# Attention head: start-up reworked (bias loads on another queue, the z0 precompute overlapped with the main loop) and the chunk turn done as a TensorE transpose

A Trainium2 kernel in raw Bass, reviewed for correctness before it was run.

## The reference

~~~python
import numpy as np
import jax
import jax.numpy as jnp
def _softmax(x, axis=-1):
    return jax.nn.softmax(x, axis=axis)
def _gelu(x):
    return jax.nn.gelu(x, approximate=True)
def _silu(x):
    return jax.nn.silu(x)
def _sigmoid(x):
    return jax.nn.sigmoid(x)
def _layernorm(x, axis=-1, eps=1e-5):
    m = jnp.mean(x, axis=axis, keepdims=True)
    v = jnp.var(x, axis=axis, keepdims=True)
    return (x - m) / jnp.sqrt(v + eps)
def _scatter_add(tgt, idx, src, axis=0):
    return tgt.at[idx].add(src)
def _segment_sum(src, seg, n):
    return jax.ops.segment_sum(src, seg, n)
kernel_name = 'mk_rec_standalone_d1_rec_9885f0'
def setup_inputs(seed: int = 0):
    np.random.seed(seed)
    _w = jnp.asarray
    def _rec_inputs():
        import jax
        import jax.numpy as jnp
        _rk = jax.random.key(seed)
        r_inputs = -8.4926e-05 + 0.999906 * jax.random.normal(jax.random.fold_in(_rk, 1), (4096, 201, 64), jnp.float32)
        return r_inputs
    r_inputs = _rec_inputs()
    def _L0_rec_setup():
        import jax, jax.numpy as jnp
        import numpy as np
        BN_EPS = 0.001
        NEG_SLOPE = 0.0003
        def _bn(x, gamma, beta, mean, var):
            return (x - mean) * jax.lax.rsqrt(var + BN_EPS) * gamma + beta
        key = jax.random.key(seed)
        ks = jax.random.split(key, 24)
        B, T, D = (4096, 200, 64)
        s = lambda fan_in: 1.0 / np.sqrt(fan_in)
        return {'inputs': jax.random.normal(ks[0], (B, T + 1, D), dtype=jnp.float32), 'att_bn_gamma': jax.random.uniform(ks[1], (3 * D,), dtype=jnp.float32, minval=0.5, maxval=1.5), 'att_bn_beta': jax.random.normal(ks[2], (3 * D,), dtype=jnp.float32) * 0.1, 'att_bn_mean': jax.random.normal(ks[3], (3 * D,), dtype=jnp.float32) * 0.1, 'att_bn_var': jax.random.uniform(ks[4], (3 * D,), dtype=jnp.float32, minval=0.5, maxval=1.5), 'att_W1': jax.random.normal(ks[5], (3 * D, 128), dtype=jnp.float32) * s(3 * D), 'att_b1': jnp.zeros((128,), jnp.float32), 'att_W2': jax.random.normal(ks[6], (128, 64), dtype=jnp.float32) * s(128), 'att_b2': jnp.zeros((64,), jnp.float32), 'att_W3': jax.random.normal(ks[7], (64, 1), dtype=jnp.float32) * s(64), 'att_b3': jnp.zeros((1,), jnp.float32), 'din_bn_gamma': jax.random.uniform(ks[8], (2 * D,), dtype=jnp.float32, minval=0.5, maxval=1.5), 'din_bn_beta': jax.random.normal(ks[9], (2 * D,), dtype=jnp.float32) * 0.1, 'din_bn_mean': jax.random.normal(ks[10], (2 * D,), dtype=jnp.float32) * 0.1, 'din_bn_var': jax.random.uniform(ks[11], (2 * D,), dtype=jnp.float32, minval=0.5, maxval=1.5), 'din_W1': jax.random.normal(ks[12], (2 * D, 200), dtype=jnp.float32) * s(2 * D), 'din_b1': jnp.zeros((200,), jnp.float32), 'din_W2': jax.random.normal(ks[13], (200, 80), dtype=jnp.float32) * s(200), 'din_b2': jnp.zeros((80,), jnp.float32), 'f_W': jax.random.normal(ks[14], (80, 1), dtype=jnp.float32) * s(80), 'f_b': jnp.zeros((1,), jnp.float32)}
    _L0_rec_all = _L0_rec_setup()
    _L0_rec_in = {k: v for k, v in _L0_rec_all.items() if k in ('att_bn_gamma', 'att_bn_beta', 'att_bn_mean', 'att_bn_var', 'att_W1', 'att_b1', 'att_W2', 'att_b2', 'att_W3', 'att_b3', 'din_bn_gamma', 'din_bn_beta', 'din_bn_mean', 'din_bn_var', 'din_W1', 'din_b1', 'din_W2', 'din_b2', 'f_W', 'f_b', )}
    del _L0_rec_all
    return {
        "r_inputs": r_inputs,
        "L0_rec_att_bn_gamma": _L0_rec_in["att_bn_gamma"],
        "L0_rec_att_bn_beta": _L0_rec_in["att_bn_beta"],
        "L0_rec_att_bn_mean": _L0_rec_in["att_bn_mean"],
        "L0_rec_att_bn_var": _L0_rec_in["att_bn_var"],
        "L0_rec_att_W1": _L0_rec_in["att_W1"],
        "L0_rec_att_b1": _L0_rec_in["att_b1"],
        "L0_rec_att_W2": _L0_rec_in["att_W2"],
        "L0_rec_att_b2": _L0_rec_in["att_b2"],
        "L0_rec_att_W3": _L0_rec_in["att_W3"],
        "L0_rec_att_b3": _L0_rec_in["att_b3"],
        "L0_rec_din_bn_gamma": _L0_rec_in["din_bn_gamma"],
        "L0_rec_din_bn_beta": _L0_rec_in["din_bn_beta"],
        "L0_rec_din_bn_mean": _L0_rec_in["din_bn_mean"],
        "L0_rec_din_bn_var": _L0_rec_in["din_bn_var"],
        "L0_rec_din_W1": _L0_rec_in["din_W1"],
        "L0_rec_din_b1": _L0_rec_in["din_b1"],
        "L0_rec_din_W2": _L0_rec_in["din_W2"],
        "L0_rec_din_b2": _L0_rec_in["din_b2"],
        "L0_rec_f_W": _L0_rec_in["f_W"],
        "L0_rec_f_b": _L0_rec_in["f_b"],
    }
def reference(r_inputs, L0_rec_att_bn_gamma, L0_rec_att_bn_beta, L0_rec_att_bn_mean, L0_rec_att_bn_var, L0_rec_att_W1, L0_rec_att_b1, L0_rec_att_W2, L0_rec_att_b2, L0_rec_att_W3, L0_rec_att_b3, L0_rec_din_bn_gamma, L0_rec_din_bn_beta, L0_rec_din_bn_mean, L0_rec_din_bn_var, L0_rec_din_W1, L0_rec_din_b1, L0_rec_din_W2, L0_rec_din_b2, L0_rec_f_W, L0_rec_f_b):
    import jax
    import jax.numpy as jnp
    def _L0_rec_ref(inputs, att_bn_gamma, att_bn_beta, att_bn_mean, att_bn_var, att_W1, att_b1, att_W2, att_b2, att_W3, att_b3, din_bn_gamma, din_bn_beta, din_bn_mean, din_bn_var, din_W1, din_b1, din_W2, din_b2, f_W, f_b):
        import jax, jax.numpy as jnp
        import numpy as np
        BN_EPS = 0.001
        NEG_SLOPE = 0.0003
        def _bn(x, gamma, beta, mean, var):
            return (x - mean) * jax.lax.rsqrt(var + BN_EPS) * gamma + beta
        user_click = inputs[:, :-1, :]
        news = inputs[:, -1, :]
        sub = news[:, None, :] - user_click
        news_b = jnp.broadcast_to(news[:, None, :], user_click.shape)
        emb = jnp.concatenate([user_click, sub, news_b], axis=-1)
        h = _bn(emb, att_bn_gamma, att_bn_beta, att_bn_mean, att_bn_var)
        h = jax.nn.relu(jnp.einsum('btf,fh->bth', h, att_W1) + att_b1)
        h = jax.nn.relu(jnp.einsum('bth,hk->btk', h, att_W2) + att_b2)
        ai = jax.nn.sigmoid(jnp.einsum('btk,ko->bto', h, att_W3) + att_b3)
        user = jnp.sum(ai * user_click, axis=1)
        x = jnp.concatenate([user, news], axis=-1)
        x = _bn(x, din_bn_gamma, din_bn_beta, din_bn_mean, din_bn_var)
        x = x @ din_W1 + din_b1
        x = jnp.where(x > 0, x, NEG_SLOPE * x)
        x = x @ din_W2 + din_b2
        x = jnp.where(x > 0, x, NEG_SLOPE * x)
        y = jax.nn.sigmoid(x @ f_W + f_b)
        return y
    y = _L0_rec_ref(r_inputs, L0_rec_att_bn_gamma, L0_rec_att_bn_beta, L0_rec_att_bn_mean, L0_rec_att_bn_var, L0_rec_att_W1, L0_rec_att_b1, L0_rec_att_W2, L0_rec_att_b2, L0_rec_att_W3, L0_rec_att_b3, L0_rec_din_bn_gamma, L0_rec_din_bn_beta, L0_rec_din_bn_mean, L0_rec_din_bn_var, L0_rec_din_W1, L0_rec_din_b1, L0_rec_din_W2, L0_rec_din_b2, L0_rec_f_W, L0_rec_f_b)
    return y
_drawn_inputs = setup_inputs
def setup_inputs(seed=0):
    import zlib
    import numpy as np
    out = dict(_drawn_inputs(seed))
    spreads = {'L0_rec_att_b1': (0.0, 0.582),
     'L0_rec_att_b2': (0.0, 0.524),
     'L0_rec_din_b1': (0.0, 0.505),
     'L0_rec_din_b2': (0.0, 0.576)}
    factors = {'L0_rec_att_bn_beta': 3.948,
     'L0_rec_att_bn_mean': 2.919,
     'L0_rec_din_bn_beta': 4.758,
     'L0_rec_din_bn_mean': 3.979}
    for name, (base, spread) in spreads.items():
        noise = np.random.default_rng([zlib.crc32(name.encode()), seed]).standard_normal(out[name].shape)
        drawn = base * np.exp(spread * noise) if base else spread * noise
        out[name] = jnp.asarray(drawn.astype(out[name].dtype))
    for name, factor in factors.items():
        out[name] = (out[name] * factor).astype(out[name].dtype)
    return out
~~~

## The kernel before

This version passed the check below.

~~~python
from contextlib import ExitStack
import concourse.bass as bass
from concourse import mybir
ALU = mybir.AluOpType
ACT = mybir.ActivationFunctionType
AX = mybir.AxisListType
F32 = mybir.dt.float32
F32R = mybir.dt.float32r
BN_EPS = 0.001
NEG_SLOPE = 0.0003
def attention_head(
    nc: bass.Bass,
    r_inputs: bass.AP,
    att_gamma: bass.AP, att_beta: bass.AP, att_mean: bass.AP, att_var: bass.AP,
    att_W1: bass.AP, att_b1: bass.AP, att_W2: bass.AP, att_b2: bass.AP, att_W3: bass.AP, att_b3: bass.AP,
    din_gamma: bass.AP, din_beta: bass.AP, din_mean: bass.AP, din_var: bass.AP,
    din_W1: bass.AP, din_b1: bass.AP, din_W2: bass.AP, din_b2: bass.AP,
    f_W: bass.AP, f_b: bass.AP,
    out: bass.AP,
):
    B, T1, D = r_inputs.shape
    T = T1 - 1
    F1 = att_W1.shape[1]
    F2 = att_W2.shape[1]
    P = 128
    BLOCKS = B // P
    CT = 8
    HALF = CT // 2
    GC = 5
    GT = GC * CT
    GROUPS = T // GT
    CHUNKS = BLOCKS * GROUPS * GC
    CW = CT * D
    CC = CT * P
    HC = HALF * P
    BANK = 512
    ND1, ND2 = din_W1.shape[1], din_W2.shape[1]
    NH = ND1 // 2
    NB = B // BANK
    BPB = BANK // P
    assert (D, F1, F2, P * BLOCKS, GT * GROUPS) == (64, 128, 64, B, T) and GROUPS == GC == 5
    with ExitStack() as ctx:
        def sb(name, shape, dt=F32):
            return ctx.enter_context(nc.sbuf_tensor(name, shape, dt))
        def psum(name, shape):
            return ctx.enter_context(nc.psum_tensor(name, shape, F32))
        def sem(name):
            return ctx.enter_context(nc.semaphore(name))
        ps_turn = psum("ps_turn", [P, CC])
        ps_x = psum("ps_x", [P, CC])
        ps_y = psum("ps_y", [P, 2 * BANK])
        ps_z = psum("ps_z", [P, BANK])
        ps_m = psum("ps_m", [P, BANK])
        u = sb("u", [P, GROUPS, GC * CW])
        split = sb("split", [P, GC, CT, 2 * D], F32R)
        xT = sb("xT", [P, GC, CC], F32R)
        h1 = sb("h1", [P, GC, CC])
        h2 = sb("h2", [P, GC * HC])
        zS = sb("zS", [P, P])
        att = sb("att", [P, GROUPS, GT])
        prod = sb("prod", [P, GC, CW + D])
        user = sb("user", [P, BLOCKS, D])
        catT = sb("catT", [P, B])
        neg_c = sb("neg_c", [P, B])
        neg_g = sb("neg_g", [P, B])
        z0 = sb("z0", [P, BLOCKS])
        news = h1[:, 0:3, :].rearrange("p a b -> p (a b)")[:, 0:(BLOCKS + 1) * D].rearrange("p (s d) -> p s d", d=D)
        ident = sb("ident", [P, P])
        ident_r = sb("ident_r", [P, P], F32R)
        w1 = sb("w1", [P, 3, F1])
        w1a, w1b, w1c = (w1[:, j, :] for j in range(3))
        w1bs = sb("w1bs", [P, F1])
        wu = sb("wu", [P, F1])
        wu_h = sb("wu_h", [P, F1], F32R)
        wu_l = sb("wu_l", [P, F1], F32R)
        wn = sb("wn", [P, F1])
        w2 = sb("w2", [P, F2])
        w3 = sb("w3", [P, 1])
        w3_at = sb("w3_at", [P, GC, 32])
        b1c, b2c, b3c, c0 = (sb(n, [P, 1]) for n in ("b1c", "b2c", "b3c", "c0"))
        bn = sb("bn", [P, 4, 4])
        bn_v, bn_q, bn_r, bn_t, bn_s, bn_b = (sb(f"bn_{x}", [P, 4]) for x in "vqrtsb")
        wd1 = sb("wd1", [P, ND1])
        wd1s = sb("wd1s", [P, ND1])
        wd2 = sb("wd2", [NH, 2, ND2])
        fw = sb("fw", [ND2, 1])
        bd1, bd1s = sb("bd1", [NH, 2]), sb("bd1s", [NH, 2])
        bd2 = sb("bd2", [ND2, 1])
        fb = sb("fb", [P, 1])
        fw_col = sb("fw_col", [ND2, 32])
        score = u[:, 0, 0:B // 4]
        split_h_done = sem("split_h_done")
        split_done = sem("split_done")
        turn_done = sem("turn_done")
        xT_done = sem("xT_done")
        x_done = sem("x_done")
        h1_done = sem("h1_done")
        y_done = sem("y_done")
        h2_done = sem("h2_done")
        prod_done = sem("prod_done")
        part_done = sem("part_done")
        z_done = sem("z_done")
        u_loaded = sem("u_loaded")
        zS_done = sem("zS_done")
        zT_done = sem("zT_done")
        att_done = sem("att_done")
        params_loaded = sem("params_loaded")
        params2_loaded = sem("params2_loaded")
        news_loaded = sem("news_loaded")
        ident_set = sem("ident_set")
        dve_step = sem("dve_step")
        root_done = sem("root_done")
        bias_mm = sem("bias_mm")
        weights_ready = sem("weights_ready")
        pre_mm = sem("pre_mm")
        pre_out = sem("pre_out")
        negated = sem("negated")
        userT_mm = sem("userT_mm")
        userT_out = sem("userT_out")
        d1_mm, d1_sum, d1_act = sem("d1_mm"), sem("d1_sum"), sem("d1_act")
        d2_mm, d2_sum, d2_act = sem("d2_mm"), sem("d2_sum"), sem("d2_act")
        d3_mm, d3_out = sem("d3_mm"), sem("d3_out")
        stored = sem("stored")
        r_blocks = r_inputs.rearrange("(s p) t d -> s p (t d)", p=P)
        def wait(eng, sem_, n):
            if not isinstance(n, int) or n > 0:
                eng.wait_ge(sem_, n)
        def exists(k):
            return not isinstance(k, int) or 0 <= k < CHUNKS
        def back(s, g, n):
            if isinstance(g, int):
                return (s, g - n) if g >= n else (s - 1, g - n + GROUPS)
            return s, g - n
        def all_groups(eng, group):
            group(-1, GROUPS - 1)
            group(0, 0)
            group(0, 1)
            group(0, 2)
            with eng.Fori(3, GROUPS) as g:
                group(0, g)
            with eng.Fori(1, BLOCKS - 1) as s:
                group(s, 0)
                group(s, 1)
                with eng.Fori(2, GROUPS) as g:
                    group(s, g)
            group(BLOCKS - 1, 0)
            group(BLOCKS - 1, 1)
            with eng.Fori(2, GROUPS - 1) as g:
                group(BLOCKS - 1, g)
            group(BLOCKS - 1, GROUPS - 1)
            group(BLOCKS, 0)
            group(BLOCKS, 1)
        def clicks(s, g, c):
            return u[:, bass.ds(g, 1), c * CW:(c + 1) * CW].rearrange("p a (q h d) -> p h (a q) d", h=2, d=D)
        def ahead(s, g):
            if isinstance(g, int):
                return (s, g + 1) if g + 1 < GROUPS else (s + 1, 0)
            return s, (g + 1) % GROUPS
        def half_view(c, part_):
            return split[:, c, :, part_ * D:(part_ + 1) * D].rearrange("p (h q) d -> p h q d", h=2)
        PARAMS, PARAMS2 = 2 * 7 + 3, 4 + 6
        DIN_SHIFT = 8 + 4 + 2 * GC + 4 + 8
        def y_bank(c):
            return ps_y[:, (c % 2) * BANK:(c % 2 + 1) * BANK]
        def d1p(b, h):
            return (ps_turn, ps_x)[b % 2][0:NH, h * BANK:(h + 1) * BANK]
        def d2p(b):
            return ps_y[0:ND2, (b % 2) * BANK:(b % 2 + 1) * BANK]
        def d1s(b, h):
            return neg_c[0:NH, (2 * (b % 2) + h) * BANK:(2 * (b % 2) + h + 1) * BANK]
        def d1v(b, h):
            return neg_c[0:NH, (4 + 2 * (b % 2) + h) * BANK:(4 + 2 * (b % 2) + h + 1) * BANK]
        def d2s(b):
            return h1[0:ND2, 0, (b % 2) * BANK:(b % 2 + 1) * BANK]
        def d2v(b):
            return neg_g[0:ND2, b * BANK:(b + 1) * BANK]
        block = ctx.enter_context(nc.Block())
        @block.sync
        def _(sp):
            sp.dma_start(news[:, 1:, :], r_inputs[:, T, :].rearrange("(s p) d -> p s d", p=P)).then_inc(news_loaded, 16)
            sp.dma_start(news[:, 0, :], r_inputs[0:P, T, :]).then_inc(news_loaded, 16)
            def load(s, g, first):
                G = s * GROUPS + g
                src = r_blocks[bass.ds(s, 1), :, bass.ds(g * (GT * D), GT * D)].rearrange("a p n -> (a p) n")
                wait(sp, u_loaded, G * 16)
                if not first:
                    sp.wait_ge(prod_done, (G - GROUPS + 1) * GC)
                sp.dma_start(u[:, bass.ds(g, 1), :].rearrange("p a n -> p (a n)"), src).then_inc(u_loaded, 16)
            for g in range(GROUPS):
                load(0, g, True)
            with sp.Fori(1, BLOCKS) as s:
                with sp.Fori(0, GROUPS) as g:
                    load(s, g, False)
            sp.wait_ge(d3_out, NB // 4)
            out_rows = out.rearrange("(r j n) o -> j r (n o)", j=4, n=BANK)
            for j in range(4):
                sp.dma_start(out_rows[j:j + 1], score[32 * j:32 * j + 1, :].rearrange("p (r n) -> p r n", n=BANK)
                             ).then_inc(stored, 16)
            sp.wait_ge(stored, 64)
        @block.gpsimd
        def _(pool):
            def load(dst, src):
                pool.dma_start(dst, src, allow_slow_non_contiguous=True).then_inc(params2_loaded, 16)
            for i, v in enumerate((din_gamma, din_beta, din_mean, din_var)):
                load(bn[:, i, 3:4], v.rearrange("(p a) -> p a", a=1))
            load(wd1[:], din_W1)
            load(wd2[:], din_W2.rearrange("(h p) n -> p h n", p=NH))
            load(bd1[:], din_b1.rearrange("(h p) -> p h", p=NH))
            load(bd2[:], din_b2.rearrange("(p a) -> p a", a=1))
            load(fw[:], f_W)
            load(fb[:], f_b.rearrange("(p a) -> p a", a=1).to_broadcast([P, 1]))
            pool.memset(ident[:], 0.0).then_inc(ident_set, 1)
            pool.wait_ge(ident_set, 1)
            nc.gpsimd.affine_select(out=ident[:], in_=ident[:], compare_op=ALU.not_equal, fill=1.0, base=0,
                                    pattern=[[-1, P]], channel_multiplier=1).then_inc(ident_set, 1)
            def group(s, g):
                for c in range(GC):
                    k = (s * GROUPS + g) * GC + c
                    if exists(k + 3):
                        c3 = (c + 3) % GC
                        s3, g3 = (s, g) if c3 == c + 3 else ahead(s, g)
                        pool.wait_ge(split_h_done, k + 4)
                        nc.gpsimd.tensor_tensor(half_view(c3, 1), clicks(s3, g3, c3),
                                                half_view(c3, 0).bitcast(F32), ALU.subtract
                                                ).then_inc(split_done, 1)
                    if exists(k - 9):
                        cb = (c - 9) % GC
                        sb_, gb = back(s, g, (9 - c + GC - 1) // GC)
                        pool.wait_ge(att_done, sb_ * GROUPS + gb + 1)
                        wait(pool, part_done, k - 9 - GC + 1)
                        nc.gpsimd.tensor_tensor(
                            prod[:, cb, 0:CW].rearrange("p (t d) -> p t d", d=D),
                            u[:, bass.ds(gb, 1), cb * CW:(cb + 1) * CW].rearrange("p a (t d) -> p (a t) d", d=D),
                            att[:, bass.ds(gb, 1), cb * CT:(cb + 1) * CT].rearrange("p a t -> p (a t)")
                            .unsqueeze(2).to_broadcast([P, CT, D]),
                            ALU.mult).then_inc(prod_done, 1)
            all_groups(pool, group)
        @block.scalar
        def _(act):
            def load(dst, src):
                act.dma_start(dst, src, allow_slow_non_contiguous=True).then_inc(params_loaded, 16)
            for lo in (0, D):
                for i, v in ((3, att_var), (0, att_gamma), (2, att_mean), (1, att_beta)):
                    load(bn[lo:lo + D, i, 0:3], v.rearrange("(j p) -> p j", p=D))
                load(w1[lo:lo + D, :, :], att_W1.rearrange("(j p) f -> p j f", p=D))
                load(b2c[lo:lo + D, :], att_b2.rearrange("(p a) -> p a", a=1))
                load(w3[lo:lo + D, :], att_W3)
            load(b1c[:], att_b1.rearrange("(p a) -> p a", a=1))
            load(b3c[:], att_b3.rearrange("(p a) -> p a", a=1).to_broadcast([P, 1]))
            load(w2[:], att_W2)
            act.wait_ge(dve_step, 1)
            act.activation(bn_q[:, 0:3], bn_v[:, 0:3], ACT.Sqrt).then_inc(root_done, 1)
            def take(step, dst, func=ACT.Copy, **kw):
                act.wait_ge(pre_mm, step + 1)
                act.activation(dst, ps_x[:, (step % 2) * BANK:(step % 2 + 1) * BANK], func, **kw).then_inc(pre_out, 1)
            for b in range(NB):
                take(b, catT[:, b * BANK:(b + 1) * BANK])
            act.wait_ge(weights_ready, 1)
            for b in range(NB):
                take(NB + b, neg_c[:, b * BANK:(b + 1) * BANK], ACT.Identity, bias=c0[:])
            act.wait_ge(dve_step, DIN_SHIFT - 7)
            act.activation(bn_q[:, 3:4], bn_v[:, 3:4], ACT.Sqrt).then_inc(root_done, 1)
            for b in range(NB):
                take(2 * NB + b, neg_g[:, b * BANK:(b + 1) * BANK], ACT.Identity, bias=b2c[:])
            act.wait_ge(pre_mm, 3 * NB + 1)
            act.activation(h2[:, 0:2 * BANK], ps_y[:], ACT.Copy).then_inc(pre_out, 1)
            act.wait_ge(pre_mm, 3 * NB + 2)
            act.activation(z0[:].rearrange("p (r j v) -> p r v j", r=2, v=4),
                           ps_x[:].rearrange("p (r v j m) -> p r v j m", r=2, v=4, m=32)[:, :, :, :, 0],
                           ACT.Identity, bias=b3c[:]).then_inc(pre_out, 1)
            act.wait_ge(pre_out, 3 * NB + 2)
            def group(s, g):
                G = s * GROUPS + g
                for c in range(GC):
                    k = G * GC + c
                    if exists(k + 1):
                        act.wait_ge(turn_done, k + 2)
                        wait(act, x_done, 2 * (k + 1 - GC + 1))
                        act.activation(xT[:, (c + 1) % GC, :], ps_turn[:], ACT.Copy).then_inc(xT_done, 1)
                    if exists(k + 3):
                        c3 = (c + 3) % GC
                        s3, g3 = (s, g) if c3 == c + 3 else ahead(s, g)
                        if c3 == 0:
                            act.wait_ge(u_loaded, (G + 2) * 16)
                        wait(act, turn_done, k + 3 - GC + 1)
                        act.activation(half_view(c3, 0), clicks(s3, g3, c3), ACT.Copy).then_inc(split_h_done, 1)
                    if c == 1 and exists(k - GC - 1):
                        wait(act, z_done, G * GC)
                        act.activation(zS[:], ps_z[:, 0:P], ACT.Copy).then_inc(zS_done, 1)
                    if c == 2 and exists(k - GC - 1):
                        sa, ga = back(s, g, 1)
                        wait(act, zT_done, G)
                        if not (isinstance(s, int) and s == 0):
                            wait(act, prod_done, (G - GROUPS) * GC + 1)
                        act.activation(
                            att[:, bass.ds(ga, 1), :].rearrange("p a (c q h) -> p (a c) q h", q=HALF, h=2),
                            ps_m[:, 0:P].rearrange("p (q m) -> p q m", m=32)[:, :, 0:2 * GC]
                            .rearrange("p q (c h) -> p c q h", h=2),
                            ACT.Sigmoid, bias=z0[:, bass.ds(sa, 1)]).then_inc(att_done, 1)
            all_groups(act, group)
            for step in range(-1, NB + 1):
                if step + 1 < NB:
                    b = step + 1
                    act.wait_ge(userT_mm, b + 1)
                    act.activation(catT[0:D, b * BANK:(b + 1) * BANK], ps_m[0:D, :], ACT.Copy).then_inc(userT_out, 1)
                if 0 <= step < NB:
                    b = step
                    act.wait_ge(d1_mm, b + 1)
                    wait(act, d1_act, b - 1)
                    for h in range(2):
                        act.activation(d1s(b, h), d1p(b, h), ACT.Identity, bias=bd1s[:, h:h + 1]).then_inc(d1_sum, 1)
                if step >= 1:
                    b = step - 1
                    act.wait_ge(d2_mm, b + 1)
                    wait(act, d2_act, b - 1)
                    act.activation(d2s(b), d2p(b), ACT.Identity, bias=bd2[:]).then_inc(d2_sum, 1)
            for r in range(NB // 4):
                act.wait_ge(d3_mm, r + 1)
                act.activation(score[:, r * BANK:(r + 1) * BANK], ps_z[:], ACT.Sigmoid, bias=fb[:]).then_inc(d3_out, 1)
        @block.tensor
        def _(pe):
            def target(step):
                wait(pe, pre_out, step - 1)
                return ps_x[:, (step % 2) * BANK:(step % 2 + 1) * BANK]
            pe.wait_ge(news_loaded, 32)
            pe.wait_ge(ident_set, 2)
            for b in range(NB):
                dst = target(b)
                for i in range(BPB):
                    s = b * BPB + i
                    mm = pe.transpose(dst[:, i * P:(i + 1) * P], news[:, s:s + 2, :].rearrange("p a d -> p (a d)"), ident[:])
                mm.then_inc(pre_mm, 1)
            pe.wait_ge(dve_step, 8)
            for j, w in enumerate((w1a, w1b, w1c)):
                mm = pe.matmul(ps_m[:, 0:1], w[D:P, :], bn_b[D:P, j:j + 1], start=(j == 0), stop=(j == 2))
            mm.then_inc(bias_mm, 1)
            pe.wait_ge(weights_ready, 1)
            for b in range(NB):
                dst = target(NB + b)
                pe.matmul(dst, wn[:], catT[:, b * BANK:(b + 1) * BANK], start=True, stop=True).then_inc(pre_mm, 1)
            for b in range(NB):
                dst = target(2 * NB + b)
                pe.wait_ge(pre_out, NB + b + 1)
                for h in range(2):
                    mm = pe.matmul(dst[h * F2:(h + 1) * F2, :], w2[:], neg_c[:, b * BANK:(b + 1) * BANK],
                                   start=True, stop=True)
                mm.then_inc(pre_mm, 1)
            pe.wait_ge(dve_step, DIN_SHIFT)
            for h in range(2):
                mm = pe.matmul(ps_m[0:NH, 1 + h:2 + h], wd1[:, h * NH:(h + 1) * NH], bn_b[:, 3:4],
                               start=True, stop=True)
            mm.then_inc(bias_mm, 1)
            pe.wait_ge(pre_out, 3 * NB)
            for b in range(NB):
                mm = pe.matmul(ps_y[32 * (b % 4):32 * (b % 4) + 32, (b // 4) * BANK:(b // 4 + 1) * BANK], w3_at[:, 0, :],
                               neg_g[:, b * BANK:(b + 1) * BANK], start=True, stop=True)
            mm.then_inc(pre_mm, 1)
            pe.wait_ge(pre_out, 3 * NB + 1)
            for v in range(NB):
                mm = pe.transpose(ps_x[:, v * P:(v + 1) * P], h2[:, v * P:(v + 1) * P], ident[:])
            mm.then_inc(pre_mm, 1)
            def group(s, g):
                G = s * GROUPS + g
                for c in range(GC):
                    k = G * GC + c
                    c1 = (c + 1) % GC
                    if exists(k + 1):
                        pe.wait_ge(split_done, k + 2)
                        wait(pe, xT_done, k + 1)
                        for i in range(CT):
                            mm = pe.matmul(ps_turn[:, i * P:(i + 1) * P], split[:, c1, i, :], ident_r[:], start=True, stop=True)
                        mm.then_inc(turn_done, 1)
                    if exists(k):
                        if isinstance(k, int) and k == CHUNKS - 1:
                            pe.wait_ge(xT_done, CHUNKS)
                        if isinstance(k, int) and k == 0:
                            pe.wait_ge(pre_out, 3 * NB + 2)
                        for h in range(2):
                            wait(pe, h1_done, 2 * (k - 1) + h + 1)
                            half = xT[:, c, h * HC:(h + 1) * HC]
                            pe.matmul(ps_x[:, h * HC:(h + 1) * HC], wu_h[:], half, start=True, stop=False)
                            pe.matmul(ps_x[:, h * HC:(h + 1) * HC], wu_l[:], half, start=False, stop=True
                                      ).then_inc(x_done, 1)
                    if c == 2 and exists(k - GC - 1):
                        wait(pe, zS_done, G)
                        wait(pe, att_done, G - 1)
                        pe.transpose(ps_m[:, 0:P], zS[:], ident[:]).then_inc(zT_done, 1)
                    if exists(k - 1):
                        cb = (c - 1) % GC
                        if isinstance(k, int) and k == CHUNKS:
                            pe.wait_ge(h1_done, 2 * CHUNKS)
                        if cb == 0:
                            wait(pe, h2_done, k - 1)
                        for h in range(2):
                            mm = pe.matmul(y_bank(cb)[h * F2:(h + 1) * F2, :], w2[:], h1[:, cb, h * HC:(h + 1) * HC],
                                           start=True, stop=True)
                        mm.then_inc(y_done, 1)
                    if exists(k - 2):
                        cb = (c - 2) % GC
                        wait(pe, h2_done, k - 1)
                        if cb == 0:
                            wait(pe, zS_done, G)
                        for q in range(HALF):
                            mm = pe.matmul(ps_z[32 * q:32 * q + 32, 0:P], w3_at[:, cb, :],
                                           h2[:, cb * HC + q * P:cb * HC + (q + 1) * P],
                                           start=(cb == 0), stop=(cb == GC - 1))
                        mm.then_inc(z_done, 1)
            all_groups(pe, group)
            for step in range(-1, NB + 2):
                if step + 1 < NB:
                    b = step + 1
                    pe.wait_ge(part_done, (b + 1) * BPB * GROUPS * GC)
                    wait(pe, userT_out, b)
                    if b == 0:
                        pe.wait_ge(att_done, CHUNKS // GC)
                    for i in range(BPB):
                        mm = pe.transpose(ps_m[0:D, i * P:(i + 1) * P], user[:, b * BPB + i, :], ident[:])
                    mm.then_inc(userT_mm, 1)
                if 0 <= step < NB:
                    b = step
                    pe.wait_ge(userT_out, b + 1)
                    wait(pe, d1_sum, 2 * (b - 1))
                    for h in range(2):
                        mm = pe.matmul(d1p(b, h), wd1s[:, h * NH:(h + 1) * NH], catT[:, b * BANK:(b + 1) * BANK],
                                       start=True, stop=True)
                    mm.then_inc(d1_mm, 1)
                if 1 <= step <= NB:
                    b = step - 1
                    pe.wait_ge(d1_act, b + 1)
                    wait(pe, d2_sum, b - 1)
                    for h in range(2):
                        mm = pe.matmul(d2p(b), wd2[:, h, :], d1v(b, h), start=(h == 0), stop=(h == 1))
                    mm.then_inc(d2_mm, 1)
                if step >= 5 and step % 4 == 1:
                    r = step // 4 - 1
                    pe.wait_ge(d2_act, 4 * r + 4)
                    wait(pe, d3_out, r)
                    for j in range(4):
                        mm = pe.matmul(ps_z[32 * j:32 * j + 32, :], fw_col[:], d2v(4 * r + j), start=True, stop=True)
                    mm.then_inc(d3_mm, 1)
        @block.vector
        def _(dve):
            steps = [0]
            def link(ins):
                steps[0] += 1
                ins.then_inc(dve_step, 1)
                dve.wait_ge(dve_step, steps[0])
            def batch_norms(cols):
                link(dve.tensor_scalar(bn_v[:, cols], bn[:, 3, cols], BN_EPS, None, ALU.add))
                dve.wait_ge(root_done, 1 if cols.start == 0 else 2)
                link(dve.reciprocal(bn_r[:, cols], bn_q[:, cols]))
                link(dve.tensor_tensor(bn_t[:, cols], bn_r[:, cols], bn_r[:, cols], ALU.mult))
                link(dve.scalar_tensor_tensor(bn_q[:, cols], bn_t[:, cols], -0.5, bn_v[:, cols], ALU.mult, ALU.mult))
                link(dve.scalar_tensor_tensor(bn_t[:, cols], bn_q[:, cols], 1.5, bn_r[:, cols], ALU.add, ALU.mult))
                link(dve.tensor_tensor(bn_s[:, cols], bn[:, 0, cols], bn_t[:, cols], ALU.mult))
                link(dve.tensor_tensor(bn_r[:, cols], bn[:, 2, cols], bn_s[:, cols], ALU.mult))
                link(dve.tensor_tensor(bn_b[:, cols], bn[:, 1, cols], bn_r[:, cols], ALU.subtract))
            dve.wait_ge(params_loaded, 16 * PARAMS)
            batch_norms(slice(0, 3))
            link(dve.tensor_scalar(w1bs[:], w1b, bn_s[:, 1:2], None, ALU.mult))
            link(dve.memset(wn[0:D, :], 0.0))
            link(dve.scalar_tensor_tensor(wn[D:P, :], w1c[D:P, :], bn_s[D:P, 2:3], w1bs[D:P, :], ALU.mult, ALU.add))
            link(dve.memset(w3_at[:], 0.0))
            for c in range(GC):
                for h in range(2):
                    link(dve.tensor_copy(w3_at[h * F2:(h + 1) * F2, c, 2 * c + h:2 * c + h + 1],
                                         w3[h * F2:(h + 1) * F2, :]))
            dve.wait_ge(bias_mm, 1)
            dve.tensor_tensor(c0[:], ps_m[:, 0:1], b1c[:], ALU.add).then_inc(weights_ready, 1)
            link(dve.scalar_tensor_tensor(wu[:], w1a, bn_s[:, 0:1], w1bs[:], ALU.mult, ALU.subtract))
            link(dve.tensor_copy(wu_h[:], wu[:]))
            link(dve.tensor_tensor(wu_l[:], wu[:], wu_h[:].bitcast(F32), ALU.subtract))
            dve.wait_ge(ident_set, 2)
            link(dve.tensor_copy(ident_r[:], ident[:]))
            dve.wait_ge(params2_loaded, 16 * PARAMS2)
            batch_norms(slice(3, 4))
            assert steps[0] == DIN_SHIFT
            link(dve.tensor_scalar(wd1s[:], wd1[:], bn_s[:, 3:4], None, ALU.mult))
            link(dve.memset(fw_col[:], 0.0))
            link(dve.tensor_copy(fw_col[:, 0:1], fw[:]))
            dve.wait_ge(bias_mm, 2)
            link(dve.tensor_tensor(bd1s[:], ps_m[0:NH, 1:3], bd1[:], ALU.add))
            dve.wait_ge(pre_mm, 3 * NB)
            dve.tensor_scalar(neg_c[:], neg_c[:], -1.0, None, ALU.mult).then_inc(negated, 1)
            dve.wait_ge(pre_mm, 3 * NB + 1)
            dve.tensor_scalar(neg_g[:], neg_g[:], -1.0, None, ALU.mult).then_inc(negated, 1)
            dve.memset(prod[:, 0, CW:], 0.0).then_inc(negated, 1)
            dve.wait_ge(negated, 3)
            def group(s, g):
                G = s * GROUPS + g
                for c in range(GC):
                    k = G * GC + c
                    if exists(k):
                        wait(dve, y_done, k - GC + 1)
                        for h in range(2):
                            dve.wait_ge(x_done, 2 * k + h + 1)
                            dve.tensor_tensor(h1[:, c, h * HC:(h + 1) * HC].rearrange("p (t b) -> p t b", b=P),
                                              ps_x[:, h * HC:(h + 1) * HC].rearrange("p (t b) -> p t b", b=P),
                                              neg_c[:, bass.ds(s * P, P)].unsqueeze(1).to_broadcast([P, HALF, P]),
                                              ALU.max).then_inc(h1_done, 1)
                    if exists(k - 1):
                        cb = (c - 1) % GC
                        s2, g2 = (s, g) if c >= 1 else back(s, g, 1)
                        dve.wait_ge(y_done, k)
                        wait(dve, z_done, k - GC)
                        dve.tensor_tensor(h2[:, cb * HC:(cb + 1) * HC].rearrange("p (t b) -> p t b", b=P),
                                          y_bank(cb).rearrange("p (t b) -> p t b", b=P),
                                          neg_g[:, bass.ds(s2 * P, P)].unsqueeze(1).to_broadcast([P, HALF, P]),
                                          ALU.max).then_inc(h2_done, 1)
                    if exists(k - 10):
                        cb = (c - 10) % GC
                        dve.wait_ge(prod_done, k - 9)
                        wait(dve, part_done, k - 10)
                        if c == GC - 1 and isinstance(g, int) and g == 1:
                            into = user[:, bass.ds(s - 1, 1), :].rearrange("p a d -> p (a d)")
                            dve.memset(prod[:, 0, CW:], 0.0)
                        else:
                            into = prod[:, (cb + 1) % GC, CW:]
                        red = dve.tensor_reduce(into, prod[:, cb, :].rearrange("p (t d) -> p d t", d=D), AX.X, ALU.add)
                        red.then_inc(part_done, 1)
            all_groups(dve, group)
            for step in range(NB + 1):
                if step < NB:
                    b = step
                    dve.wait_ge(d1_sum, 2 * (b + 1))
                    wait(dve, d2_mm, b - 1)
                    dve.scalar_tensor_tensor(d1v(b, 0), d1s(b, 0), NEG_SLOPE, d1s(b, 0), ALU.mult, ALU.max)
                    dve.scalar_tensor_tensor(d1v(b, 1), d1s(b, 1), NEG_SLOPE, d1s(b, 1), ALU.mult, ALU.max
                                             ).then_inc(d1_act, 1)
                if step >= 1:
                    b = step - 1
                    dve.wait_ge(d2_sum, b + 1)
                    dve.scalar_tensor_tensor(d2v(b), d2s(b), NEG_SLOPE, d2s(b), ALU.mult, ALU.max).then_inc(d2_act, 1)
_INS = ["r_inputs"] + ["L0_rec_" + n for n in (
    "att_bn_gamma", "att_bn_beta", "att_bn_mean", "att_bn_var",
    "att_W1", "att_b1", "att_W2", "att_b2", "att_W3", "att_b3",
    "din_bn_gamma", "din_bn_beta", "din_bn_mean", "din_bn_var",
    "din_W1", "din_b1", "din_W2", "din_b2", "f_W", "f_b")]
def kernel(**inputs):
    import numpy as _np
    import concourse.bacc as _bacc
    from concourse import mybir as _mybir
    from concourse.bass_utils import run_bass_kernel_spmd as _run
    nc = _bacc.Bacc("TRN2", target_bir_lowering=False, num_devices=1)
    arrays, args = {}, []
    for name in _INS:
        a = _np.ascontiguousarray(inputs[name])
        arrays[f"in_{name}"] = a
        args.append(nc.dram_tensor(f"in_{name}", a.shape, _mybir.dt.from_np(a.dtype), kind="ExternalInput").ap())
    users = inputs["r_inputs"].shape[0]
    args.append(nc.dram_tensor("out_0", (users, 1), _mybir.dt.float32, kind="ExternalOutput").ap())
    attention_head(nc, *args)
    r = _run(nc, [arrays], core_ids=[0])
    return r.results[0]["out_0"]
~~~

## The change

The change shortens the prologue. The small bias and weight loads leave the ScalarE queue for the GpSimd queue under their own semaphore. The per-user logit offset `z0` is computed through `ps_z` and `ps_m`, with rows evacuated in group 0 and columns transposed in group 1, so the main pipeline starts before it is finished. Its staging buffer borrows space in `prod`, which is idle until the first weighted product. The eight per-chunk turns become `pe.transpose` on float32r data instead of matmuls by an identity.

~~~diff
--- before.py
+++ after.py
@@ -63,8 +63,9 @@
         catT = sb("catT", [P, B])
         neg_c = sb("neg_c", [P, B])
         neg_g = sb("neg_g", [P, B])
         z0 = sb("z0", [P, BLOCKS])
+        z0_scratch = prod[:, 0:3, :].rearrange("p a b -> p (a b)")[:, 0:2 * BANK]
         news = h1[:, 0:3, :].rearrange("p a b -> p (a b)")[:, 0:(BLOCKS + 1) * D].rearrange("p (s d) -> p s d", d=D)
         ident = sb("ident", [P, P])
         ident_r = sb("ident_r", [P, P], F32R)
         w1 = sb("w1", [P, 3, F1])
@@ -104,8 +105,9 @@
         zS_done = sem("zS_done")
         zT_done = sem("zT_done")
         att_done = sem("att_done")
         params_loaded = sem("params_loaded")
+        biases_loaded = sem("biases_loaded")
         params2_loaded = sem("params2_loaded")
         news_loaded = sem("news_loaded")
         ident_set = sem("ident_set")
         dve_step = sem("dve_step")
@@ -157,9 +159,9 @@
                 return (s, g + 1) if g + 1 < GROUPS else (s + 1, 0)
             return s, (g + 1) % GROUPS
         def half_view(c, part_):
             return split[:, c, :, part_ * D:(part_ + 1) * D].rearrange("p (h q) d -> p h q d", h=2)
-        PARAMS, PARAMS2 = 2 * 7 + 3, 4 + 6
+        PARAMS, BIASES, PARAMS2 = 2 * 5, 7, 4 + 6
         DIN_SHIFT = 8 + 4 + 2 * GC + 4 + 8
         def y_bank(c):
             return ps_y[:, (c % 2) * BANK:(c % 2 + 1) * BANK]
         def d1p(b, h):
@@ -198,10 +200,16 @@
                              ).then_inc(stored, 16)
             sp.wait_ge(stored, 64)
         @block.gpsimd
         def _(pool):
-            def load(dst, src):
-                pool.dma_start(dst, src, allow_slow_non_contiguous=True).then_inc(params2_loaded, 16)
+            def load(dst, src, loaded=params2_loaded):
+                pool.dma_start(dst, src, allow_slow_non_contiguous=True).then_inc(loaded, 16)
+            load(b1c[:], att_b1.rearrange("(p a) -> p a", a=1), biases_loaded)
+            for lo in (0, D):
+                load(w3[lo:lo + D, :], att_W3, biases_loaded)
+                load(b2c[lo:lo + D, :], att_b2.rearrange("(p a) -> p a", a=1), biases_loaded)
+            load(w2[:], att_W2, biases_loaded)
+            load(b3c[:], att_b3.rearrange("(p a) -> p a", a=1).to_broadcast([P, 1]), biases_loaded)
             for i, v in enumerate((din_gamma, din_beta, din_mean, din_var)):
                 load(bn[:, i, 3:4], v.rearrange("(p a) -> p a", a=1))
             load(wd1[:], din_W1)
             load(wd2[:], din_W2.rearrange("(h p) n -> p h n", p=NH))
@@ -242,13 +250,8 @@
             for lo in (0, D):
                 for i, v in ((3, att_var), (0, att_gamma), (2, att_mean), (1, att_beta)):
                     load(bn[lo:lo + D, i, 0:3], v.rearrange("(j p) -> p j", p=D))
                 load(w1[lo:lo + D, :, :], att_W1.rearrange("(j p) f -> p j f", p=D))
-                load(b2c[lo:lo + D, :], att_b2.rearrange("(p a) -> p a", a=1))
-                load(w3[lo:lo + D, :], att_W3)
-            load(b1c[:], att_b1.rearrange("(p a) -> p a", a=1))
-            load(b3c[:], att_b3.rearrange("(p a) -> p a", a=1).to_broadcast([P, 1]))
-            load(w2[:], att_W2)
             act.wait_ge(dve_step, 1)
             act.activation(bn_q[:, 0:3], bn_v[:, 0:3], ACT.Sqrt).then_inc(root_done, 1)
             def take(step, dst, func=ACT.Copy, **kw):
                 act.wait_ge(pre_mm, step + 1)
@@ -261,17 +264,25 @@
             act.wait_ge(dve_step, DIN_SHIFT - 7)
             act.activation(bn_q[:, 3:4], bn_v[:, 3:4], ACT.Sqrt).then_inc(root_done, 1)
             for b in range(NB):
                 take(2 * NB + b, neg_g[:, b * BANK:(b + 1) * BANK], ACT.Identity, bias=b2c[:])
-            act.wait_ge(pre_mm, 3 * NB + 1)
-            act.activation(h2[:, 0:2 * BANK], ps_y[:], ACT.Copy).then_inc(pre_out, 1)
-            act.wait_ge(pre_mm, 3 * NB + 2)
-            act.activation(z0[:].rearrange("p (r j v) -> p r v j", r=2, v=4),
-                           ps_x[:].rearrange("p (r v j m) -> p r v j m", r=2, v=4, m=32)[:, :, :, :, 0],
-                           ACT.Identity, bias=b3c[:]).then_inc(pre_out, 1)
-            act.wait_ge(pre_out, 3 * NB + 2)
+            def z0_rows():
+                for r, bank in enumerate((ps_z, ps_m)):
+                    act.wait_ge(pre_mm, 3 * NB + 1 + r)
+                    act.activation(z0_scratch[:, r * BANK:(r + 1) * BANK], bank[:], ACT.Copy).then_inc(pre_out, 1)
+            def z0_columns():
+                for r in range(2):
+                    act.wait_ge(pre_mm, 3 * NB + 3 + r)
+                    act.activation(z0[:, 16 * r:16 * r + 16].rearrange("p (j v) -> p v j", v=4),
+                                   ps_m[:].rearrange("p (v j m) -> p v j m", v=4, m=32)[:, :, :, 0],
+                                   ACT.Identity, bias=b3c[:]).then_inc(pre_out, 1)
+                act.wait_ge(pre_out, 3 * NB + 4)
             def group(s, g):
                 G = s * GROUPS + g
+                if isinstance(G, int) and G == 0:
+                    z0_rows()
+                if isinstance(G, int) and G == 1:
+                    z0_columns()
                 for c in range(GC):
                     k = G * GC + c
                     if exists(k + 1):
                         act.wait_ge(turn_done, k + 2)
@@ -350,40 +361,50 @@
                 mm = pe.matmul(ps_m[0:NH, 1 + h:2 + h], wd1[:, h * NH:(h + 1) * NH], bn_b[:, 3:4],
                                start=True, stop=True)
             mm.then_inc(bias_mm, 1)
             pe.wait_ge(pre_out, 3 * NB)
-            for b in range(NB):
-                mm = pe.matmul(ps_y[32 * (b % 4):32 * (b % 4) + 32, (b // 4) * BANK:(b // 4 + 1) * BANK], w3_at[:, 0, :],
-                               neg_g[:, b * BANK:(b + 1) * BANK], start=True, stop=True)
-            mm.then_inc(pre_mm, 1)
-            pe.wait_ge(pre_out, 3 * NB + 1)
-            for v in range(NB):
-                mm = pe.transpose(ps_x[:, v * P:(v + 1) * P], h2[:, v * P:(v + 1) * P], ident[:])
-            mm.then_inc(pre_mm, 1)
+            pe.wait_ge(dve_step, DIN_SHIFT + 4)
+            for r, bank in enumerate((ps_z, ps_m)):
+                for j in range(4):
+                    b = 4 * r + j
+                    mm = pe.matmul(bank[32 * j:32 * j + 32, :], w3_at[:, 0, :], neg_g[:, b * BANK:(b + 1) * BANK],
+                                   start=True, stop=True)
+                mm.then_inc(pre_mm, 1)
+            def z0_columns():
+                for r in range(2):
+                    pe.wait_ge(pre_out, 3 * NB + 2 + r)
+                    for v in range(4):
+                        mm = pe.transpose(ps_m[:, v * P:(v + 1) * P],
+                                          z0_scratch[:, (4 * r + v) * P:(4 * r + v + 1) * P], ident[:])
+                    mm.then_inc(pre_mm, 1)
             def group(s, g):
                 G = s * GROUPS + g
+                if isinstance(G, int) and G == 1:
+                    z0_columns()
                 for c in range(GC):
                     k = G * GC + c
                     c1 = (c + 1) % GC
                     if exists(k + 1):
                         pe.wait_ge(split_done, k + 2)
                         wait(pe, xT_done, k + 1)
                         for i in range(CT):
-                            mm = pe.matmul(ps_turn[:, i * P:(i + 1) * P], split[:, c1, i, :], ident_r[:], start=True, stop=True)
+                            mm = pe.transpose(ps_turn[:, i * P:(i + 1) * P].bitcast(F32R), split[:, c1, i, :], ident_r[:])
                         mm.then_inc(turn_done, 1)
                     if exists(k):
                         if isinstance(k, int) and k == CHUNKS - 1:
                             pe.wait_ge(xT_done, CHUNKS)
                         if isinstance(k, int) and k == 0:
-                            pe.wait_ge(pre_out, 3 * NB + 2)
+                            pe.wait_ge(pre_out, 3 * NB)
                         for h in range(2):
                             wait(pe, h1_done, 2 * (k - 1) + h + 1)
                             half = xT[:, c, h * HC:(h + 1) * HC]
                             pe.matmul(ps_x[:, h * HC:(h + 1) * HC], wu_h[:], half, start=True, stop=False)
                             pe.matmul(ps_x[:, h * HC:(h + 1) * HC], wu_l[:], half, start=False, stop=True
                                       ).then_inc(x_done, 1)
                     if c == 2 and exists(k - GC - 1):
                         wait(pe, zS_done, G)
+                        if isinstance(G, int) and G == 1:
+                            pe.wait_ge(pre_out, 3 * NB + 4)
                         wait(pe, att_done, G - 1)
                         pe.transpose(ps_m[:, 0:P], zS[:], ident[:]).then_inc(zT_done, 1)
                     if exists(k - 1):
                         cb = (c - 1) % GC
@@ -397,8 +418,10 @@
                         mm.then_inc(y_done, 1)
                     if exists(k - 2):
                         cb = (c - 2) % GC
                         wait(pe, h2_done, k - 1)
+                        if isinstance(k, int) and k == 2:
+                            pe.wait_ge(pre_out, 3 * NB + 1)
                         if cb == 0:
                             wait(pe, zS_done, G)
                         for q in range(HALF):
                             mm = pe.matmul(ps_z[32 * q:32 * q + 32, 0:P], w3_at[:, cb, :],
@@ -459,18 +482,19 @@
             batch_norms(slice(0, 3))
             link(dve.tensor_scalar(w1bs[:], w1b, bn_s[:, 1:2], None, ALU.mult))
             link(dve.memset(wn[0:D, :], 0.0))
             link(dve.scalar_tensor_tensor(wn[D:P, :], w1c[D:P, :], bn_s[D:P, 2:3], w1bs[D:P, :], ALU.mult, ALU.add))
+            dve.wait_ge(biases_loaded, 16 * BIASES)
+            dve.wait_ge(bias_mm, 1)
+            dve.tensor_tensor(c0[:], ps_m[:, 0:1], b1c[:], ALU.add).then_inc(weights_ready, 1)
+            link(dve.scalar_tensor_tensor(wu[:], w1a, bn_s[:, 0:1], w1bs[:], ALU.mult, ALU.subtract))
+            link(dve.tensor_copy(wu_h[:], wu[:]))
+            link(dve.tensor_tensor(wu_l[:], wu[:], wu_h[:].bitcast(F32), ALU.subtract))
             link(dve.memset(w3_at[:], 0.0))
             for c in range(GC):
                 for h in range(2):
                     link(dve.tensor_copy(w3_at[h * F2:(h + 1) * F2, c, 2 * c + h:2 * c + h + 1],
                                          w3[h * F2:(h + 1) * F2, :]))
-            dve.wait_ge(bias_mm, 1)
-            dve.tensor_tensor(c0[:], ps_m[:, 0:1], b1c[:], ALU.add).then_inc(weights_ready, 1)
-            link(dve.scalar_tensor_tensor(wu[:], w1a, bn_s[:, 0:1], w1bs[:], ALU.mult, ALU.subtract))
-            link(dve.tensor_copy(wu_h[:], wu[:]))
-            link(dve.tensor_tensor(wu_l[:], wu[:], wu_h[:].bitcast(F32), ALU.subtract))
             dve.wait_ge(ident_set, 2)
             link(dve.tensor_copy(ident_r[:], ident[:]))
             dve.wait_ge(params2_loaded, 16 * PARAMS2)
             batch_norms(slice(3, 4))
@@ -481,12 +505,11 @@
             dve.wait_ge(bias_mm, 2)
             link(dve.tensor_tensor(bd1s[:], ps_m[0:NH, 1:3], bd1[:], ALU.add))
             dve.wait_ge(pre_mm, 3 * NB)
             dve.tensor_scalar(neg_c[:], neg_c[:], -1.0, None, ALU.mult).then_inc(negated, 1)
-            dve.wait_ge(pre_mm, 3 * NB + 1)
+            dve.wait_ge(pre_mm, 3 * NB + 2)
             dve.tensor_scalar(neg_g[:], neg_g[:], -1.0, None, ALU.mult).then_inc(negated, 1)
-            dve.memset(prod[:, 0, CW:], 0.0).then_inc(negated, 1)
-            dve.wait_ge(negated, 3)
+            dve.wait_ge(negated, 2)
             def group(s, g):
                 G = s * GROUPS + g
                 for c in range(GC):
                     k = G * GC + c
@@ -510,8 +533,11 @@
                     if exists(k - 10):
                         cb = (c - 10) % GC
                         dve.wait_ge(prod_done, k - 9)
                         wait(dve, part_done, k - 10)
+                        if isinstance(k, int) and k == 10:
+                            dve.memset(prod[:, 0, CW:], 0.0).then_inc(negated, 1)
+                            dve.wait_ge(negated, 3)
                         if c == GC - 1 and isinstance(g, int) and g == 1:
                             into = user[:, bass.ds(s - 1, 1), :].rearrange("p a d -> p (a d)")
                             dve.memset(prod[:, 0, CW:], 0.0)
                         else:
~~~

## The check

The check is the build for the chip, then a run in the instruction-level simulator with its race detector on. The run must end, and the outputs must be finite and agree with the reference within bounds. The ways it can end:

A. it passes
B. a data race: two accesses to the same memory (SBUF, PSUM or DRAM) that nothing orders, a PSUM bank conflict among them
C. a semaphore race: a wait that different increments can meet, or an increment or clear that is not ordered with a wait and can change what the wait sees
D. deadlock or hang: instructions wait on each other for ever, whether the build finds the cycle, the simulator stops, or the run times out
E. NaN or inf turns up in an output or on the way
F. wrong values: finite, but they differ from the reference by more than the check allows
G. a read of memory that was never written or still holds another tile's data, or an access out of bounds
H. the build refuses the kernel: no space, an operand or instruction that the hardware rules do not allow, or a check of the builder such as low-precision accumulation
I. the chip stops the program with an error

## The review, before the run

**Staging in `prod` (the riskiest reuse).** `z0_scratch` is the first 1024 columns of flattened `prod`: all of slot 0 (576) and 448 columns of slot 1.
- ScalarE writes it in `z0_rows`, raising `pre_out` to 25 and 26. TensorE reads it after `pe.wait_ge(pre_out, 3 * NB + 2 + r)`, which is 26 and 27.
- The first foreign write is Pool's product at k=9 (cb=0), behind `att_done >= 1`. That sigmoid follows `zT_done`, which follows TensorE's `pe.wait_ge(pre_out, 3 * NB + 4)`. Both transposes are finished by then.
- The zeroing of `prod[:, 0, CW:]` would now damage the scratch if it stayed in the prologue. It moved to k==10, after `dve.wait_ge(prod_done, k - 9)`, and `negated >= 3` precedes the reduction. `group(0, 2)` is called with plain integers, so the k==10 test does fire.

**`ps_z`.** The z0 matmuls fill all four quadrants and all 512 columns. ScalarE copies them out (`pre_out` 25). The first loop write is at k=2, guarded by `pe.wait_ge(pre_out, 3 * NB + 1)`. Safe.

**`ps_m`.**
- DVE's last prologue read is `bd1s`, link 38. TensorE waits `DIN_SHIFT + 4` = 38 before overwriting.
- The row copy is `pre_out` 26, and the first column transpose waits for 26. The second waits for 27, after the first column read.
- The attention transpose at G=1, c=2 waits for 28. No bank is shared by two engines at once.

**`ps_x`, `ps_y`, `h2`.** The prologue's last `ps_x` read is `pre_out` 24, and k=0 waits `3 * NB`. `ps_y` and `h2` are no longer touched early.

**Counts.**
- ScalarE issues 2×5 loads for `PARAMS` = 10. Pool issues 1+2+2+1+1 = 7 for `BIASES`, and still 10 for `PARAMS2`.
- DVE links are now 8, 3, 3, 11, 1, 8 = 34, so `DIN_SHIFT` holds and `DIN_SHIFT - 7` still names the second `bn_v`.
- `pre_mm` ends at 28, as does `pre_out`; each has one producing engine.

**Loads against uses.** DVE waits for all biases before `c0` and `weights_ready`. TensorE (`w2`) and ScalarE (`b2c`, `b3c`) both wait for `weights_ready`. `w3_at` is built after that wait and is complete by link 25.

**Negation.** `neg_g` is negated only after `pre_mm >= 26`, when both z0 matmul sets have read it.

**Deadlock.**
- ScalarE's `z0_rows` needs only prologue matmuls.
- TensorE reaches G=1 needing `xT_done` 5 and `split_done` 6, which ScalarE and Pool provide in G=0.
- The handshake then runs 26→27→27→28→28, with neither side needing later work of the other.

**Layout.** Row 32j of bank r, column 128v+p, is user block 16r+4j+v. After the transpose it sits at column 128v+32j. The destination `"p (j v) -> p v j"` on `z0[:, 16r:16r+16]` gives 16r+4j+v, which matches. Every element read was written.

**Transpose (least trusted).** `pe.transpose(ps_turn[...].bitcast(F32R), split[...], ident_r[:])` has the same operands and 128×128 shape as the old matmul. The Trainium skill's PSUM page says that a transpose writes its input dtype uncast, which explains the bitcast. The output stays four bytes wide in unit steps, so the half-word hazards do not apply. `split` and `ident_r` are produced as float32r, and ScalarE reads the result as fp32. The values pass through at least as exactly as before. What remains open is whether the builder accepts transpose mode on float32r; no line of the kernel settles it.

Chances: A 83%, B 4%, C 1%, D 2%, E 1%, F 2%, G 1%, H 5%, I 1%.

Forecast: A

## The result

The version passed the check.

## Which parts matter

Each of these was run through the same check:

- the change without its part at lines 265 to 364 (from `act.wait_ge(pre_mm, 3 * NB + 1)`) of the kernel before: deadlocked ("DeadlockException: Deadlock detected! / simulate(): machine quiescent with 28 timeline(s) still parked — deadlock: /   core 0 I-155: parked on SemWait { wait: SyncWait { sync_type: semaphore, id: 100, ant_name: Some("split_h_done"), wait_mode: sem_ge_imm, wait_value: Some(12), wait_reg: None }, receive_overhead_ns: 35 }")
- the change without its part at lines 371 to 386 (from `mm = pe.matmul(ps_turn[:, i * P:(i + 1) * P], split[:, c1, i, :], iden`) of the kernel before: passed the check
- the change without its part at lines 468 to 514 (from `dve.wait_ge(bias_mm, 1)`) of the kernel before: was refused by the build ("AssertionError:  /   line 581, in kernel: attention_head(nc, *args) /   line 464, in attention_head: @block.vector")

## Why

**The z0 handshake.** `pre_mm` and `pre_out` both stand at 3 * NB = 24 before the z0 steps and must now reach 28.
- TensorE raises `pre_mm` to 25 and 26 with the row matmuls.
- ScalarE's `z0_rows` raises `pre_out` to 25 and 26.
- `z0_columns` on the two engines then alternates 27, 27, 28, 28.

The run without the part at lines 265 to 364 shows what an incomplete move costs. That part holds the new z0 code of both ScalarE and TensorE.
- The restored ScalarE prologue ends with `pre_out` at 26, and nothing later raises it.
- Further on, at G=1, c=2 (k=7), TensorE still meets `pe.wait_ge(pre_out, 3 * NB + 4)` and waits for 28. The transpose that raises `zT_done` stands after that wait.
- ScalarE, late in its own k=7, waits on `wait(act, zT_done, G)`. By then it has done 3 + 8 = 11 split copies.
- Pool at k=8 runs `pool.wait_ge(split_h_done, k + 4)`, which is 12. That matches the tool's "split_h_done" with "Some(12)". Pool is the only engine that waits on it.

**`ps_m`.** DVE's `bd1s` read is link 38, and `pe.wait_ge(dve_step, DIN_SHIFT + 4)` is 38, so the row matmuls come after it. The column transposes wait for `pre_out` 26 and 27.

The attention transpose is ordered in more than one way. The explicit wait for 28 is one way. Another is `wait(pe, zS_done, G)`: ScalarE makes that first `zS` copy at c=1 of G=1, after `z0_columns()` has ended with `act.wait_ge(pre_out, 3 * NB + 4)`.

The run without the part at lines 371 to 386 had neither the explicit wait nor the `pe.transpose` turns, and its k=0 wait was 26 again. It passed, as the second path allows.

**Staging in `prod`.** The scratch covers slot 0 and 448 columns of slot 1. ScalarE waits for `pre_mm` 28 before its first sigmoid, so both transposes have read the scratch by then. Pool's first product waits for that sigmoid through `att_done`.

The zeroing of `prod[:, 0, CW:]` now stands at k==10, behind `prod_done` 1. A memset left in the prologue would have no order against the row copy into those columns (not run).

**DVE order.** The links still total 34: 8 + 3 + 3 + 11 + 1 + 8. The build refusal fits a count that went wrong. Keeping the old `wu` block at lines 468 to 472 beside its new copy gives 37 links, and `assert steps[0] == DIN_SHIFT` in the vector block fails. The printed message names the block but not the assertion.

That refusal came before any simulation, so it says nothing of the other edits in the same part: the `3 * NB + 2` wait before `neg_g` is negated, and the moved memset. With the old `3 * NB + 1`, DVE could negate `neg_g` while the second set of matmuls still reads it (not run).

**The float32r transpose.** The whole version passes with it, and the run above passes with the matmul. Both forms therefore build and meet the bounds. No run shown compares their bits or their time.

**Not settled.** No run removes the k==2 wait on `ps_z`, the wait for link 38 or the `biases_loaded` wait alone. That the last two are needed rests on reading. The k==2 wait looks implied already: at k=1 TensorE waits for `xT_done` 2, which ScalarE raises, in its own program order, after both row copies.

## On a chip

No chip run is shown. The Trainium skill's PSUM page says that two engines on one bank and quadrant at once raise an error and can corrupt data, so the new `ps_z` and `ps_m` hand-overs rest there on the same semaphores as in the simulator. Whether a float32r transpose gives the same values on silicon, and whether the new prologue is faster, is left open by everything shown.

## The review in hindsight

The forecast was right. The deciding step was the count of the handshake, "26→27→27→28→28", together with the check that each `prod`, `ps_z` and `ps_m` hand-over has a wait.

One attribution was true but not the whole story. The review says "The attention transpose at G=1, c=2 waits for 28", and it rests the `prod` argument on that same TensorE wait. The run without it passed. `wait(pe, zS_done, G)` already stands behind ScalarE's `act.wait_ge(pre_out, 3 * NB + 4)`, and ScalarE's own wait for `pre_mm` 28 covers the scratch. Following `zS_done` back to its producer would have shown both.

The doubt left open, whether the builder takes transpose mode on float32r, was fairly placed, since no line of the kernel settles it. The passing build does. Counting `DIN_SHIFT` afresh was worth doing: the build refusal with the old block left in is what a wrong link count produces.

## What to carry to other kernels

When a prologue step moves into the main loop, recount every semaphore it raises against every wait that names it, on all engines: putting the old z0 steps back while the loop kept its new wait left a wait for 28 against a count of 26 and deadlocked. When instructions counted by position are reordered, check that the old copy is gone; an assertion on the total, as here, can catch a leftover copy at build, though not a wrong order with the same total. Before crediting a wait with keeping two engines apart, see whether an earlier wait already implies it, because a version without it may pass just the same.
